# A change to a kernel

A Trainium2 kernel in raw Bass. Each change is traced through the code before it is run; then its result is given, and at the end why.

## The inputs

From the reference program:

~~~python
kernel_name = 'mk_seq_preln_d1_jaxref_r8_fa7e70'
_drawn_inputs = setup_inputs
def setup_inputs(seed: int=0):
    np.random.seed(seed)
    _w = jnp.asarray
    def _L0_attn_setup():
        import jax, jax.numpy as jnp
        import numpy as np
        D = 128
        H = 16
        DH = D // H
        B, N = (4, 128)
        key = jax.random.key(seed)
        k0, k1, k2 = jax.random.split(key, 3)
        x = jax.random.normal(k0, (B, N, D), jnp.float32)
        Wkqv = jax.random.normal(k1, (H, D, 2 * D + DH), jnp.float32) * 0.02
        bkqv = jnp.zeros((H, 2 * D + DH), jnp.float32)
        Wp = jax.random.normal(k2, (D, D), jnp.float32) * 0.02
        bp = jnp.zeros((D,), jnp.float32)
        return {'x': x, 'Wkqv': Wkqv, 'bkqv': bkqv, 'Wp': Wp, 'bp': bp}
    _L0_attn_in = _L0_attn_setup()
    def _L0_ffn_setup():
        import jax, jax.numpy as jnp
        import numpy as np
        B, S, H = (2, 256, 128)
        E_ROUTED = 8
        TOP_K = 2
        I = 256
        key = jax.random.key(seed)
        ks = jax.random.split(key, 9)
        s = 0.02
        return {'x': jax.random.normal(ks[0], (B, S, H), dtype=jnp.float32), 'shared_gate': jax.random.normal(ks[1], (I, H), dtype=jnp.float32) * s, 'shared_up': jax.random.normal(ks[2], (I, H), dtype=jnp.float32) * s, 'shared_down': jax.random.normal(ks[3], (H, I), dtype=jnp.float32) * s, 'gate_w': jax.random.normal(ks[4], (E_ROUTED, H, I), dtype=jnp.float32) * s, 'up_w': jax.random.normal(ks[5], (E_ROUTED, H, I), dtype=jnp.float32) * s, 'down_w': jax.random.normal(ks[6], (E_ROUTED, I, H), dtype=jnp.float32) * s, 'router_w': jax.random.normal(ks[7], (E_ROUTED, H), dtype=jnp.float32) * s, 'routing_bias': jnp.zeros((E_ROUTED,), dtype=jnp.float32)}
    _L0_ffn_in = _L0_ffn_setup()
    _d = {'L0_attn_x': _L0_attn_in['x'], 'L0_attn_Wkqv': _L0_attn_in['Wkqv'], 'L0_attn_bkqv': _L0_attn_in['bkqv'], 'L0_attn_Wp': _L0_attn_in['Wp'], 'L0_attn_bp': _L0_attn_in['bp'], 'L0_ffn_shared_gate': _L0_ffn_in['shared_gate'], 'L0_ffn_shared_up': _L0_ffn_in['shared_up'], 'L0_ffn_shared_down': _L0_ffn_in['shared_down'], 'L0_ffn_gate_w': _L0_ffn_in['gate_w'], 'L0_ffn_up_w': _L0_ffn_in['up_w'], 'L0_ffn_down_w': _L0_ffn_in['down_w'], 'L0_ffn_router_w': _L0_ffn_in['router_w'], 'L0_ffn_routing_bias': _L0_ffn_in['routing_bias']}
    _x0 = _d['L0_attn_x']
    _d['L0_attn_x'] = jax.random.normal(jax.random.fold_in(jax.random.key(seed), 1), (8, 512, 128), dtype=_x0.dtype)
    del _x0
    return _d
def setup_inputs(seed=0):
    import zlib
    import numpy as np
    out = dict(_drawn_inputs(seed))
    spreads = {'L0_attn_bkqv': (0.0, 0.351), 'L0_attn_bp': (0.0, 0.1), 'L0_ffn_routing_bias': (0.0, 0.8)}
    factors = {'L0_attn_Wkqv': 8.0,
     'L0_ffn_shared_gate': 6.671,
     'L0_ffn_shared_up': 6.474,
     'L0_ffn_shared_down': 6.428,
     'L0_ffn_gate_w': 8.0,
     'L0_ffn_up_w': 8.0,
     'L0_ffn_down_w': 8.0,
     'L0_ffn_router_w': 8.0}
    for name, (base, spread) in spreads.items():
        noise = np.random.default_rng([zlib.crc32(name.encode()), seed]).standard_normal(out[name].shape)
        drawn = base * np.exp(spread * noise) if base else spread * noise
        out[name] = jnp.asarray(drawn.astype(out[name].dtype))
    for name, factor in factors.items():
        out[name] = (out[name] * factor).astype(out[name].dtype)
    return out
~~~

## The kernel

This version passes the check below. Parts that the changes do not touch are left out, as marked.

~~~python
import concourse.bass as bass
from concourse import mybir
import numpy as np
from contextlib import ExitStack
F32 = mybir.dt.float32
F32R = mybir.dt.float32r
BF16 = mybir.dt.bfloat16
F16 = mybir.dt.float16
I32 = mybir.dt.int32
ALU = mybir.AluOpType
ACT = mybir.ActivationFunctionType
AX = mybir.AxisListType
P = 128
B, N, D = 8, 512, 128
H, DH = 16, 8
E, I = 8, 256
TB = N // P
TOK = B * N
TILES = B * TB
# ... lines 20 to 24 left out
EW = 2 * I + 2 * D
KINDS = 3
ROOTS = (B - 1) * TB + H + 1
FIRST_HEADS = 2
XN_RING = 6
# ... lines 30 to 36 stand in the diff
EX_BATCHES = 4
EX_TILES = EX_BATCHES * TB
CHUNK = P // E
# ... lines 40 to 49 stand in the diff
RSQRT_MAGIC = float(0x5F3759DF)
def f(ap):
# ... lines 52 to 57 left out
def tiles(nc, ctx):
    return lambda name, shape, dtype: ctx.enter_context(nc.sbuf_tensor(name, shape, dtype))
# ... lines 60 to 65 left out
class Chain:
    def __init__(self, eng, sem, turn, per):
        self.eng, self.sem, self.base, self.n, self.per = eng, sem, turn * (per or 0), 0, per
    def link(self, ins):
        ins.then_inc(self.sem, 1)
        self.n += 1
        self.eng.wait_ge(self.sem, self.base + self.n)
    def end(self):
# ... lines 74 to 83 left out
    link(nc.vector.scalar_tensor_tensor(out=t, in0=y, scalar=0.25 ** step, in1=v, op0=ALU.mult, op1=ALU.mult))
    if step < RSQRT_STEPS - 1:
        nc.vector.scalar_tensor_tensor(out=v, in0=t, scalar=-3.0, in1=v, op0=ALU.add, op1=ALU.mult)
    link(nc.vector.scalar_tensor_tensor(out=y, in0=t, scalar=-3.0, in1=y, op0=ALU.add, op1=ALU.mult))
# ... lines 88 to 91 left out
    link(nc.vector.tensor_scalar(y, y, RSQRT_END, None, ALU.mult))
class Mem:
# ... lines 94 to 101 stand in the diff
        self.c_dram = nc.dram_tensor("c_dram", (B * H * TB, P), F16, kind="Internal").ap()
        sb = nc.alloc_sbuf_tensor
        self.ident = sb("ident", [P, P], F32)
        self.bp_bc = sb("bp_bc", [P, D], F32)
        self.rb_bc = sb("rb_bc", [P, E], F32)
        self.order = sb("order", [P, E], F32)
        self.x_sb = sb("x_sb", [P, TILES, D], F32)
        self.stats = sb("stats", [P, TILES, 2], F32)
        self.rstd = sb("rstd", [P, TILES], F32)
        self.wp = sb("wp", [P, D], F32)
        self.rwh = sb("rwh", [P, E], F16)
        self.rwl = sb("rwl", [P, E], F16)
        self.inv_logit = sb("inv_logit", [P, 1], F32)
        self.xh = sb("xh", [P, TOK], F16)
        self.xl = sb("xl", [P, TOK], F16)
        self.shared_raw = self.xl[:, 2 * N:2 * N + 2 * EW].bitcast(F32)
        self.ones = sb("ones", [P, P], F32)
        self.same_head = self.ones
        self.ones16 = sb("ones16", [P, P], F16)
        self.before = sb("before", [P, P], F16)
        self.same_expert = sb("same_expert", [P, E], F32)
        self.earlier = sb("earlier", [P, 2 * CHUNK, E], F16)
        self.full_tiles = sb("full_tiles", [P, FULL], F32)
# ... lines 125 to 130 stand in the diff
        self.inv_gate = sb("inv_gate", [P, 1], F32)
        self.gu_scale = sb("gu_scale", [P, 1], F32)
        self.inv_down = sb("inv_down", [P, 1], F32)
        self.psum = [nc.alloc_psum_tensor(f"bank{i}", [P, 512], F32) for i in range(8)]
    def open_attention(self, nc, ctx):
        sb = tiles(nc, ctx)
# ... lines 137 to 150 left out
        self.rows = sb("rows", [P, HN_RING, TB, 2 * D], F16)
# ... lines 152 to 155 left out
def prepare(nc, m, ctx):
    sb, sem = tiles(nc, ctx), nc.alloc_semaphore
# ... lines 158 to 185 left out
    with nc.Block() as block:
        @block.sync
        def _(sp):
# ... lines 189 to 210 left out
        def _(act):
# ... lines 212 to 235 left out
        def _(pool):
# ... lines 237 to 258 left out
            nc.gpsimd.memset(m.lower_experts[:, :, :], float(WIDE)).then_inc(tables, 1)
            nc.gpsimd.iota(m.steps[:, 0:FULL], pattern=[[WIDE, FULL]], base=0, channel_multiplier=0).then_inc(tables, 1)
# ... lines 261 to 266 stand in the diff
            nc.gpsimd.affine_select(out=m.lower_experts[:, :, :], in_=m.lower_experts[:, :, :], compare_op=ALU.is_gt, fill=0.0, base=0, pattern=[[1, E], [-1, E]], channel_multiplier=0)
            nc.gpsimd.tensor_copy(m.full_tiles[:, :], m.steps[:, 0:FULL])
            nc.gpsimd.tensor_copy(m.tile_start[:, :], m.steps[:, FULL:FULL + WORD])
            nc.gpsimd.tensor_copy(m.earlier[:, :, :], m.same_expert[:, :].unsqueeze(1).to_broadcast([P, 2 * CHUNK, E])).then_inc(tables, 1)
            pool.wait_ge(tables, 5)
            in_order = m.earlier[:, 0:P // E, :]
            nc.gpsimd.affine_select(out=in_order, in_=in_order, compare_op=ALU.is_gt, fill=0.0, base=0, pattern=[[E, P // E], [0, E]], channel_multiplier=-1).then_inc(tables, 1)
            pool.wait_ge(tables, 6)
        @block.vector
        def _(dve):
            def row_maxima(g):
                dve.wait_ge(m_done, g + 1)
                nc.vector.tensor_reduce(out=row_max[:, seg(g, MG)], in_=m.psum[2 + g][:, :].rearrange("p (h d) -> p h d", h=MG), axis=AX.X, op=ALU.max, apply_absolute_value=True).then_inc(row_max_ready, 1)
# ... lines 280 to 336 left out
        def _(pe):
# ... lines 338 to 371 left out
UNITS = B * H
# ... lines 373 to 376 left out
LAG = 10
LOW_AT = GROUP + 2
PV_AT = GROUP - 1 + LAG + 2
FFN_AT = UNITS + LAG
SORTS = 7
PLACE_LATE = -(-(PV_AT - LOW_AT) // GROUP)
STEPS = {"rinv": 0, "mult": 2, "proj": 4, "stats": 6, "aggr": 6, "newton0": 6, "newton1": 7, "newton2": 7, "norm": 8, "split": 10, "logits": 15}
# ... lines 384 to 393 stand in the diff
    if (name, b) == ("logits", B - 2):
        return first_step(b) + LATE_LOGITS
    return first_step(b) + (STEPS if b < B - 1 else LAST_STEPS)[name]
def part_step_at(name, g):
    return first_step(SORTED[g][1] // TB - 1) + PART_STEPS[g].get(name, NEVER)
# ... lines 399 to 401 left out
    return next((b for b in range(B) if step_at(name, b) == t), None)
def late_at(name, t):
    return step_at(name, B - 1) == t
def part_at(name, t):
    return next((g for g in range(len(SORTED)) if part_step_at(name, g) == t), None)
# ... lines 407 to 421 left out
ZERO_AT, ZERO_EVERY, ZERO_TILES = 12, 3, 13
# ... lines 423 to 430 left out
def turns_before(t):
    return sum(1 for at, _, _ in T_USES if at < t)
def weighed_before(t):
# ... lines 434 to 444 stand in the diff
        self.whole = quad is None
# ... lines 446 to 467 stand in the diff
first_down = [min(FFN_AT + u + LATE for u, unit in enumerate(units) if unit.job == j and unit.finishes) for j in range(len(jobs))]
job_bank = []
for j in range(len(jobs)):
# ... lines 471 to 477 stand in the diff
def downs_by(u):
    return sum(1 for unit in units[:u + 1] if unit.finishes)
def downs_that_read(u):
# ... lines 481 to 492 stand in the diff
            slots[g, i] = at // 6
            at += 3 if at < 6 * FFN_AT else 4
    return slots
SEND_SLOT = plan_sends()
def sends_at(t):
    return [(g, t0 + i // 2, i % 2) for g, (t0, t1) in enumerate(SPLITS) for i in range(2 * (t1 - t0)) if SEND_SLOT[g, i] == t]
def plan_fetches():
# ... lines 500 to 509 stand in the diff
LAST_FETCH = max(FETCH_SLOT.values())
# ... lines 511 to 515 left out
    return sum(1 for kind, _ in jobs[:job + 1] if kind != "quad")
def added_at(b):
    return FFN_AT + LATE + 1 + next(u for u, unit in enumerate(units) if unit.expert == E and unit.batch == b and unit.finishes)
def rows_at(i):
# ... lines 520 to 528 left out
def body(nc, m, ctx):
    sb, sem = tiles(nc, ctx), nc.alloc_semaphore
# ... lines 531 to 533 left out
    def t_bank(t):
        return m.psum[O_BANK if t < FFN_AT else T_BANK]
# ... lines 536 to 554 left out
    wh, wl, rows, xn, xst, m32 = m.wh, m.wl, m.rows, m.xn, m.xst, m.m32
# ... lines 556 to 565 left out
    mixed = sb("mixed", [P, TB, E], F32)
    MOST = max(t1 - t0 for t0, t1 in SPLITS)
# ... lines 568 to 588 stand in the diff
    guh, gul = qh[:, 0:GU_RING, :], qh[:, GU_RING:2 * GU_RING, :]
    yst = ql[:, 0:2 * X_RING, :].rearrange("p r n -> p (r n)").bitcast(F32).rearrange("p (r n) -> p r n", n=N)
    def yg(t):
        return p_sb[t // 5][:, t % 5 * 2 * D:(t % 5 + 1) * 2 * D].rearrange("p (k d) -> p k d", k=2)
# ... lines 593 to 610 left out
    rows_sent = [sem(f"rows_sent{b}") for b in range(B)]
# ... lines 612 to 622 stand in the diff
            def load_weights(e):
                sp.dma_start(wraw[e % 2][:, 0:I], m.gate_w[e, :, :]).then_inc(w_loaded[e % 2], 16)
                sp.dma_start(wraw[e % 2][:, I:2 * I], m.up_w[e, :, :]).then_inc(w_loaded[e % 2], 16)
                sp.dma_start(wraw[e % 2][:, 2 * I:EW].rearrange("p (k d) -> p k d", k=2), m.down_w[e, :, :].rearrange("(k p) d -> p k d", p=P)).then_inc(w_loaded[e % 2], 16)
# ... lines 627 to 684 left out
            sp.wait_ge(low_placed, 16 * GROUPS)
# ... lines 686 to 702 stand in the diff
                sp.wait_ge(y_taken, taken_after(b))
# ... lines 704 to 706 left out
        def _(pool):
# ... lines 708 to 716 left out
            for t in range(SLOTS):
# ... lines 718 to 765 left out
                for g, i, k in sends_at(t):
                    if (i, k) == (SPLITS[g][0], 0):
                        pool.wait_ge(place_ready, g + 1)
# ... lines 769 to 788 stand in the diff
            def project(u):
# ... lines 790 to 881 left out
            def after_attention(t):
# ... lines 883 to 917 left out
                if (g := part_at("count", t)) is not None:
                    turn("count", g)
                    pe.wait_ge(picked_ready, g + 1)
                    for c, (t0, t1) in enumerate(CHUNKS[g]):
                        last = nc.tensor.matmul(t_bank(t)[0:(t1 - t0) * E, c * P:(c + 1) * P], picked[:, t0:t1, :].rearrange("p t e -> p (t e)"), m.ones16[:, :], start=True, stop=True)
# ... lines 923 to 949 stand in the diff
                nc.tensor.matmul(out, hi, x_h, start=True, stop=False)
                nc.tensor.matmul(out, hi, x_l, start=False, stop=False)
                return nc.tensor.matmul(out, lo, x_h, start=False, stop=True)
            def up(u):
# ... lines 954 to 970 left out
                else:
                    quad = unit.quad
# ... lines 973 to 999 left out
            def down(u):
# ... lines 1001 to 1013 left out
                for a in range(unit.n):
                    part = lambda gs, k: gs[:, u % GU_RING, k * WIDE + a * P:k * WIDE + (a + 1) * P]
                    last = down_tile(bank, (unit.a + a) * D, lambda k: part(guh, k), lambda k: part(gul, k), lambda w, k: w[:, bass.ds(row + (2 * I + k * D), D)])
                last.then_inc(y_done, 1)
            for t in range(SLOTS):
                if t < UNITS:
                    project(t)
                if (g := group_at(t, LOW_AT)) is not None:
                    pe.wait_ge(max_ready, 3 * GROUP * (g + 1))
                    turn("low", g)
                    nc.tensor.transpose(t_bank(t)[:, 0:P], low[g % 2][:, :], m.ident[:, :]).then_inc(t_filled, 1)
# ... lines 1025 to 1034 left out
                for k in range(3):
                    if 0 <= t - LAG < UNITS:
                        score(t - LAG, k)
# ... lines 1038 to 1045 stand in the diff
                    down(u - LATE)
                if t >= FFN_AT:
                    after_attention(t)
        @block.scalar
        def _(act):
            def split_rows(t):
                if (b := batch_at("split", t)) is not None:
# ... lines 1053 to 1055 left out
                    if b >= HN_RING:
                        act.wait_ge(rows_sent[b - HN_RING], 16 * 2 * TB)
                        act.wait_ge(x_stored, 16 * (b - HN_RING + 1))
                    nc.scalar.activation(rows[:, b % HN_RING, :, 0:D], hn[:, :, :], ACT.Copy, scale=LIFT).then_inc(xh_ready, 1)
            for t in range(SLOTS):
# ... lines 1061 to 1102 left out
                if (g := group_at(t, PV_AT)) is not None:
                    act.wait_ge(oT_ready, g + 1)
# ... lines 1105 to 1112 stand in the diff
                    act.wait_ge(v_done, B)
                    act.wait_ge(al_ready, B - 1)
                    nc.scalar.activation(wh[:, E * EW + k * I:E * EW + (k + 1) * I], m.shared_raw[:, k * I:(k + 1) * I], ACT.Copy, scale=m.w_scale[:, k:k + 1]).then_inc(wh_ready, 1)
                if (i := next((i for i in range(E * KINDS) if w_split_at(i) == t), None)) is not None:
                    e, k = divmod(i, KINDS)
                    act.wait_ge(w_loaded[e % 2], 48 * (E // 2 + e // 2 + 1))
                    nc.scalar.activation(wh[:, e * EW + k * I:e * EW + (k + 1) * I], wraw[e % 2][:, k * I:(k + 1) * I], ACT.Copy, scale=m.w_scale[:, k:k + 1]).then_inc(wh_ready, 1)
                u = t - FFN_AT
                if (unit := unit_at(u - LATE - 1)) and unit.quad and unit.last_of_job:
                    quad, q = unit.quad, unit.quad.q
                    act.wait_ge(y_done, downs_by(u - LATE - 1))
                    if q >= X_RING:
                        act.wait_ge(ys_stored[q % X_RING], 16 * (q // X_RING))
                    nc.scalar.activation(yst[:, q % X_RING, 0:quad.n * D], m.psum[YB[job_bank[unit.job]]][:, 0:quad.n * D], ACT.Copy).then_inc(yst_ready, 1)
# ... lines 1127 to 1135 left out
                    nc.scalar.activation(guh[:, v % GU_RING, 0:unit.width], gu[:, v % DEEP, 0:unit.width], ACT.Copy).then_inc(guh_ready, 1)
# ... lines 1137 to 1143 stand in the diff
                    nc.scalar.activation(xh[:, seg(B - 1, N)], t_bank(t)[:, :], ACT.Copy, scale=LIFT).then_inc(late_xh_ready, 1)
                if t >= FFN_AT:
# ... lines 1146 to 1153 left out
        def _(dve):
            w_links = Chain(dve, w_chain, 0, None)
            post = Chain(dve, post_chain, 0, None)
            sort = Chain(dve, sort_chain, 0, None)
            def take_products(t):
                if late_at("spread", t):
                    dve.wait_ge(t_filled, T_TURN["spread", 0] + 1)
                    dve.wait_ge(late_o_placed, 16)
                    nc.vector.tensor_tensor(onT[:, :], o_all[:, :], t_bank(t)[:, :], ALU.mult).then_inc(t_taken, 1)
                if (b := batch_at("proj", t)) is not None:
# ... lines 1164 to 1166 left out
                    nc.vector.tensor_tensor(x, t_bank(t)[:, :].rearrange("p (t d) -> p t d", t=TB), x, ALU.add).then_inc(t_taken, 1)
                if (b := batch_at("logits", t)) is not None:
# ... lines 1169 to 1171 left out
                    nc.vector.scalar_tensor_tensor(out=lg[:, b % 2, :, :], in0=t_bank(t)[:, 0:TB * E].rearrange("p (t e) -> p t e", e=E), scalar=m.inv_logit[:, :],
# ... lines 1173 to 1182 stand in the diff
                    n = len(CHUNKS[g]) * P + E
                    nc.vector.tensor_copy(ranks[:, 0:n], t_bank(t)[:, 0:n]).then_inc(t_taken, 1)
                if late_at("late_copy", t):
# ... lines 1186 to 1188 left out
                    nc.vector.scalar_tensor_tensor(out=xl[:, seg(B - 1, N)], in0=t_bank(t)[:, :], scalar=LIFT, in1=xh[:, seg(B - 1, N)], op0=ALU.mult, op1=ALU.subtract).then_inc(t_taken, 1)
                if (b := batch_at("split", t)) is not None:
                    dve.wait_ge(xh_ready, b + 1)
                    nc.vector.scalar_tensor_tensor(out=rows[:, b % HN_RING, :, D:2 * D], in0=hn[:, :, :], scalar=LIFT, in1=rows[:, b % HN_RING, :, 0:D], op0=ALU.mult, op1=ALU.subtract).then_inc(xl_ready, 1)
            def attend(t):
                if t < UNITS:
# ... lines 1195 to 1197 left out
                    nc.vector.tensor_tensor(ql[:, t % RING, :], m.psum[Q_BANK][:, :], qh[:, t % RING, :], ALU.subtract).then_inc(ql_ready, 1)
# ... lines 1199 to 1307 left out
            def send_rows(t):
                c = sort
                for g, k in sorts_at(t):
                    t0, t1 = SORTED[g]
                    T = t1 - t0
# ... lines 1313 to 1318 left out
                    else:
                        r, stage = divmod(k - 1, 3)
                        src, s_ = (p_, x)[r], sel[:, r, 0:T, :]
                        best, first = top[:, 2 * r, t0:t1], top[:, 2 * r + 1, t0:t1]
# ... lines 1323 to 1328 left out
                        else:
# ... lines 1330 to 1332 left out
                            elif g < PARTS:
                                nc.vector.tensor_tensor(picked[:, t0:t1, :], sel[:, 0, 0:T, :], s_, ALU.add).then_inc(picked_ready, 1)
# ... lines 1335 to 1342 left out
                if part_at("mix", t) is not None:
                    for k in range(2):
# ... lines 1345 to 1363 stand in the diff
                    for k in range(2):
                        last = nc.vector.tensor_tensor(sel[:, k, 0:T, :], sel[:, k, 0:T, :], slot_of[:, 0:T, :], ALU.mult)
                    c.link(last)
                    for k in range(2):
# ... lines 1368 to 1380 stand in the diff
            def combine(i):
# ... lines 1382 to 1393 left out
            def feed_forward(u):
                if (unit := unit_at(u - LATE - 1)) and unit.whole and unit.finishes:
                    b, y = unit.batch, m.psum[YB[job_bank[unit.job]]]
                    dve.wait_ge(y_done, downs_by(u - LATE - 1))
# ... lines 1398 to 1457 left out
def kernel(**inputs):
# ... lines 1459 to 1462 left out
    for name, short in _INS.items():
        a = np.ascontiguousarray(inputs[name])
        arrays[f"in_{short}"] = a
        io.append(nc.dram_tensor(f"in_{short}", a.shape, mybir.dt.from_np(a.dtype), kind="ExternalInput").ap())
    io.append(nc.dram_tensor("out", (B, N, D), F32, kind="ExternalOutput").ap())
    io.append(nc.dram_tensor("w_dram", (TILES * E, P), F32, kind="Internal").ap())
# ... lines 1469 to 1471 left out
~~~

## The check

Each version is built for the chip and then run in the instruction-level simulator with its race detector on. The run must end, and the outputs must be finite and agree with the reference within bounds. A version can fail by a data race, a semaphore race, a deadlock, NaN or inf, wrong values, a read of memory that it has not written, or a refusal by the build. The simulator fills memory that was never written with NaN and refuses most reads of bytes that still belong to an earlier tile. The race detector takes semaphore waits and drains, with what follows from them, as order. Queue order serves between TensorE's matmuls and transposes, except in the row-tile case below; on another engine it does not order a compute instruction's write after an earlier compute instruction's read, whatever the distance. It also counts as data races, when nothing orders them, two engines on one PSUM bank and 32-partition quadrant, reads included; two matmuls from different row tiles of one tiling mode into one bank and quadrant; and two Pool instructions in which different Q7 cores both read or both write the same 16 partitions, the cores being counted from each operand's start partition. A wait on an engine's compute instruction covers its earlier compute instructions. Most reads of SBUF or PSUM bytes last written under another tensor's name are refused, padding included.

## Change 1, to the kernel above

~~~diff
--- before.py
+++ after.py
@@ -30,7 +30,7 @@
 HN_RING = 6
 W_BOUND = 4096.0
 GU_BOUND = 32.0 / W_BOUND ** 2
-SPLITS = ((0, 16), (16, 28))
+SPLITS = ((0, 16), (16, 24), (24, 28))
 PARTS = len(SPLITS)
 ROUTED = SPLITS[-1][1]
 SORTED = SPLITS + ((ROUTED, TILES),)
@@ -40,10 +40,14 @@
 CHUNKS = tuple(tuple((t, min(t + CHUNK, t1)) for t in range(t0, t1, CHUNK)) for t0, t1 in SPLITS)
 WORD = 8
 WIDE = 2 * P
-SLOT_PAIRS = tuple(2 * (t1 - t0) * P // WIDE + E - 1 for t0, t1 in SPLITS)
-SLOT_TILES = tuple(2 * n for n in SLOT_PAIRS)
+PAIRS_BY = tuple(2 * t1 * P // WIDE + E - 1 for _, t1 in SPLITS)
+PAIRS = PAIRS_BY[-1]
+SLOT_TILES = 2 * PAIRS
 FULL = max(t1 - t0 for t0, t1 in SPLITS) * P // WIDE
-WORDS = tuple(-(-n // WORD) for n in SLOT_PAIRS)
+WORDS = -(-PAIRS // WORD)
+REGIONS = PARTS + 1
+FULL_QUADS = (2 * SPLITS[0][1] * P // WIDE - (E - 1)) // 2
+assert 2 * FULL_QUADS <= WORD
 SCALE = float(D) ** -0.5
 EPS = 1e-5
 MASKED = -1e30
@@ -94,8 +98,8 @@
     def __init__(self, nc, io):
         (self.x, self.Wkqv, self.bkqv, self.Wp, self.bp, self.shared_gate, self.shared_up, self.shared_down, self.gate_w,
          self.up_w, self.down_w, self.router_w, self.routing_bias, self.out, self.w_dram) = io
-        self.xs_dram = [nc.dram_tensor(f"xs_dram{g}", (n * P, 2 * D), F16, kind="Internal").ap() for g, n in enumerate(SLOT_TILES)]
-        self.ys_dram = [nc.dram_tensor(f"ys_dram{g}", (n * P, D), F32, kind="Internal").ap() for g, n in enumerate(SLOT_TILES)]
+        self.xs_dram = nc.dram_tensor("xs_dram", (SLOT_TILES * P, 2 * D), F16, kind="Internal").ap()
+        self.ys_dram = nc.dram_tensor("ys_dram", (SLOT_TILES * P, D), F32, kind="Internal").ap()
         self.o_dram = nc.dram_tensor("o_dram", (B * H // 4 * P, N), F32, kind="Internal").ap()
         self.r_dram = nc.dram_tensor("r_dram", (B * P, N // DH), F32, kind="Internal").ap()
         self.x_dram = nc.dram_tensor("x_dram", (TOK, 2 * D), F16, kind="Internal").ap()
@@ -125,6 +129,7 @@
         self.lower_experts = sb("lower_experts", [P, E, E], F32)
         self.tile_start = sb("tile_start", [P, WORD], F32)
         self.octal = sb("octal", [P, WORD], F32)
+        self.signs = sb("signs", [P, REGIONS, E], F32)
         self.steps = sb("steps", [P, FULL + WORD], I32)
         self.w_max = sb("w_max", [P, E + 1, KINDS], F32)
         self.w_scale = sb("w_scale", [P, KINDS], F32)
@@ -261,6 +266,9 @@
             nc.gpsimd.iota(m.steps[:, FULL:FULL + WORD], pattern=[[WIDE, WORD]], base=0, channel_multiplier=WIDE * WORD).then_inc(tables, 1)
             for i in range(WORD):
                 nc.gpsimd.memset(m.octal[:, i:i + 1], float(E ** i))
+            nc.gpsimd.memset(m.signs[:, :, 1:E], 1.0)
+            nc.gpsimd.memset(m.signs[:, 0, 0:1], 0.0)
+            nc.gpsimd.memset(m.signs[:, 1:REGIONS, 0], 1.0 - E)
             pool.wait_ge(tables, 4)
             pool.wait_ge(same_expert_ready, 1)
             nc.gpsimd.affine_select(out=m.before[:, :], in_=m.ones16[:, :], compare_op=ALU.is_gt, fill=0.0, base=0, pattern=[[1, P]], channel_multiplier=-1)
@@ -384,10 +392,11 @@
 LATE_LOGITS = 16
 NEVER = 10 ** 6
 LAST_STEPS = {"gather": 1, "rinv": 2, "spread": 4, "mult": NEVER, "proj": 7, "stats": 8, "aggr": 9, "newton0": 10, "newton1": 10, "newton2": 11, "norm": 11, "late": 13, "late_copy": 14, "logits": 16, "exp": 17, "split": NEVER}
-PART_STEPS = ({"sort": 18, "weigh": 22, "count": 23, "rank": 27, "place": 27, "expert": 30, "send": 28},
-              {"sort": 18, "weigh": 30, "count": 22, "rank": 24, "place": 25, "expert": 26, "send": 26},
+PART_STEPS = ({"sort": 18, "weigh": 22, "count": 23, "rank": 27, "base": 28, "slots": 29, "place": 29, "next": 30, "expert": 31, "send": 30},
+              {"sort": 18, "weigh": 22, "count": 23, "rank": 27, "base": 27, "slots": 28, "place": 28, "next": 29, "send": 29},
+              {"sort": 18, "weigh": 30, "count": 22, "rank": 24, "base": 24, "slots": 25, "place": 25, "expert": 26, "send": 26},
               {"sort": 18, "weigh": 20, "mix": 21})
-SORT_LATE = (0, 0, 0, 1, 2, 3, 4), (0, 0, 1, 1, 2, 2, 3), (0, 0, 0, 0, 1, 1, 1)
+SORT_LATE = (0, 0, 0, 1, 2, 3, 4), (0, 0, 0, 1, 2, 3, 4), (0, 0, 1, 1, 2, 2, 3), (0, 0, 0, 0, 1, 1, 1)
 def first_step(b):
     return PV_AT + H - GROUP + 2 + H * b
 def step_at(name, b):
@@ -434,11 +443,12 @@
     return sum(1 for g in range(GROUPS) if PV_AT + GROUP * g < t)
 assert not any(group_at(at, PV_AT) is not None for at, _, _ in T_USES if at < FFN_AT)
 X_RING, GU_RING, LATE, DEEP = 4, 6, 4, 3
-ORDER = ("part", 0), ("dense", B - 1), ("part", 1), ("shared", tuple(range(B)))
+QUADS = -(-SLOT_TILES // 4)
+ORDER = ("quads", (0, FULL_QUADS)), ("shared", (0, 1, 2, 3, 4, 5)), ("quads", (FULL_QUADS, QUADS)), ("shared", (6,)), ("dense", B - 1), ("shared", (7,))
 QUIET = 2
 class Quad:
-    def __init__(self, q, part, first, n):
-        self.q, self.part, self.first, self.n, self.rows = q, part, first, n, slice(first * P, (first + n) * P)
+    def __init__(self, q, n):
+        self.q, self.first, self.n, self.rows = q, 4 * q, n, slice(4 * q * P, (4 * q + n) * P)
 class Unit:
     def __init__(self, batch, expert, half, quad, a, n, job):
         self.batch, self.expert, self.half, self.quad, self.a, self.n, self.job = batch, expert, half, quad, a, n, job
@@ -446,22 +456,20 @@
         self.width = N if self.whole else n * WIDE
         self.finishes = half == 1 if self.whole else True
         self.last_of_job = half == 1 if self.whole else a + n == quad.n
-quads, units, jobs, part_begins, part_ends = [], [], [], [], []
+quads, units, jobs = [], [], []
 for kind, n in ORDER:
-    if kind != "part":
+    if kind != "quads":
         for b, e in ([(b, E) for b in n] if kind == "shared" else [(n, e) for e in range(E)]):
             for half in range(2):
                 units.append(Unit(b, e, half, None, 0, 0, len(jobs)))
             jobs.append((kind, (b, e)))
     else:
-        part_begins.append(len(units))
-        for first in range(0, SLOT_TILES[n], 4):
-            quad = Quad(len(quads), n, first, min(4, SLOT_TILES[n] - first))
+        for q in range(*n):
+            quad = Quad(q, min(4, SLOT_TILES - 4 * q))
             quads.append(quad)
             for a in range(0, quad.n, 2):
                 units.append(Unit(None, None, None, quad, a, 2, len(jobs)))
             jobs.append(("quad", quad.q))
-        part_ends.append(len(units))
 UNITS_F = len(units)
 quad_ends = [max(u + 1 for u, unit in enumerate(units) if unit.quad is quad) for quad in quads]
 T_LAST = max(t for t, _, _ in T_USES)
@@ -471,7 +479,9 @@
     job_bank.append(0 if first_down[j] <= T_LAST + 1 else 1 - job_bank[-1])
 before_job = [max((i for i in range(j) if job_bank[i] == job_bank[j]), default=None) for j in range(len(jobs))]
 SLOTS = FFN_AT + UNITS_F + LATE + 4
-FETCH_AT = tuple(FFN_AT + end + LATE + 3 for end in part_ends)
+QUADS_BY = tuple(-(-2 * n // 4) for n in PAIRS_BY)
+FETCH_AT = tuple(FFN_AT + quad_ends[n - 1] + LATE + 3 for n in QUADS_BY)
+word_units = [next(u for u, unit in enumerate(units) if unit.quad and 2 * unit.quad.q + unit.a // 2 == WORD * w) for w in range(WORDS)]
 COMBINE_LATE = 5
 def unit_at(u):
     return units[u] if 0 <= u < UNITS_F else None
@@ -481,12 +491,12 @@
     while not units[u].finishes:
         u += 1
     return downs_by(u)
-def stores_before(part, k):
-    return sum(1 for quad in quads if quad.part <= part and quad.q % X_RING == k)
+def stores_before(n, k):
+    return sum(1 for q in range(n) if q % X_RING == k)
 def plan_sends():
-    slots = {}
+    slots, at = {}, 0
     for g, (t0, t1) in enumerate(SPLITS):
-        at = 6 * part_step_at("send", g)
+        at = max(at, 6 * part_step_at("send", g))
         for i in range(2 * (t1 - t0)):
             while at < 6 * FFN_AT and (FFN_AT - at // 6 <= QUIET or any(step_at("norm", b) == at // 6 for b in range(B))):
                 at += 1
@@ -500,10 +510,10 @@
     slots, x = {}, 0
     for g, (t0, t1) in enumerate(SPLITS):
         for i in range(2 * t0, 2 * t1):
-            x = max(x, -(-FETCH_AT[g] * 3 // 2))
-            while sends_at(x * 2 // 3):
+            x = max(x, -(-FETCH_AT[g] * 5 // 3))
+            while sends_at(x * 3 // 5):
                 x += 1
-            slots[i] = x * 2 // 3
+            slots[i] = x * 3 // 5
             x += 1
     return slots
 FETCH_SLOT = plan_fetches()
@@ -568,21 +578,27 @@
     pr = sb("pr", [P, MOST, E], F32)
     eq = sb("eq", [P, MOST, E], F32)
     picked = sb("picked", [P, TILES, E], F16)
-    totals = sb("totals", [P, sum(len(c) for c in CHUNKS), P], F16)
+    totals = sb("totals", [P, len(CHUNKS[0]), P], F16)
     above = sb("above", [P, E, FULL], F32)
     n_tiles = sb("n_tiles", [P, E], F32)
     stacked = sb("stacked", [P, E, E], F32)
-    first_slot = sb("first_slot", [P, PARTS, E], F32)
+    regions = sb("regions", [P, REGIONS, E], F32)
+    room = sb("room", [P, E], F32)
+    excess = sb("excess", [P, E], F32)
+    jump = sb("jump", [P, E], F32)
+    over = sb("over", [P, E], F32)
+    open_at = sb("open_at", [P, E], F32)
+    base = sb("base", [P, 1], F32)
     slot_of = eq
     slot = sb("slot", [P, 2, MOST], F32)
-    passed = sb("passed", [P, WORD, E - 1], F32)
     expert_of = sb("expert_of", [P, WORD], F32)
-    word = sb("word", [P, PARTS], F32)
+    word = sb("word", [P, 2], F32)
     sel = sb("sel", [P, 2, MOST, E], F32)
+    passed = sel[:, :, :, :].rearrange("p k t e -> p (k t e)").rearrange("p (i c) -> p i c", i=WORD)
     top = sb("top", [P, 4, TILES], F32)
     ranks = sb("ranks", [P, len(CHUNKS[0]) * P + E], F32)
     place = sb("place", [P, 2, TILES], I32)
-    tile_expert = sb("tile_expert", [P, PARTS], I32)
+    tile_expert = sb("tile_expert", [P, 2], I32)
     weight = sb("weight", [P, 2, TILES], F32)
     xsh, xsl = (w[:, :, :].rearrange("p h d -> p (h d)").rearrange("p (r n) -> p r n", n=N) for w in (m.mh, m.ml))
     sg, gu = (x[:, 0:2 * DEEP * N].bitcast(F32).rearrange("p (r n) -> p r n", n=N) for x in (m.ah, m.al))
@@ -612,11 +628,9 @@
     xs_loaded = [sem(f"xs_loaded{k}") for k in range(X_RING)]
     ys_stored = [sem(f"ys_stored{k}") for k in range(X_RING)]
     fetched = [sem(f"fetched{b}") for b in range(B)]
-    zero_fills = [(g, first, min(ZERO_TILES, n - first)) for g, n in enumerate(SLOT_TILES) for first in range(0, n, ZERO_TILES)]
+    zero_fills = [(first, min(ZERO_TILES, SLOT_TILES - first)) for first in range(0, SLOT_TILES, ZERO_TILES)]
     max_load_at = [0 if e < 2 else -(-(W_MAX_AT + W_MAX_EVERY * (e - 2) - 3) // GROUP) for e in range(E)]
     split_load_at = [-(-((w_low_at(KINDS * (e - 1) - 1) if e >= 2 else W_SPLIT_AT - 2 * GROUP) - LOW_AT) // GROUP) for e in range(E)]
-    def part_of(b):
-        return next(g for g, (t0, t1) in enumerate(SPLITS) if t0 <= b * TB < t1)
     with nc.Block() as block:
         @block.sync
         def _(sp):
@@ -686,17 +700,18 @@
             sp.wait_ge(q_done, UNITS)
             for quad in quads:
                 q = quad.q
-                if quad.first == 0:
-                    t0, t1 = SPLITS[quad.part]
-                    for b in range(t0 // TB, t1 // TB):
+                if q == 0:
+                    for b in range(SPLITS[0][1] // TB):
                         sp.wait_ge(rows_sent[b], 16 * 2 * TB)
-                if q == X_RING:
+                if q == FULL_QUADS:
                     store_rows(B - 2)
                     turn_rows(B - 2)
+                    for b in range(SPLITS[0][1] // TB, ROUTED // TB):
+                        sp.wait_ge(rows_sent[b], 16 * 2 * TB)
                 if q >= X_RING:
                     sp.wait_ge(gate_up, quad_ends[q - X_RING])
                 for k, x in enumerate((xsh, xsl)):
-                    sp.dma_start_transpose(x[:, q % X_RING, 0:quad.n * P], m.xs_dram[quad.part][quad.rows, k * D:(k + 1) * D]).then_inc(xs_loaded[q % X_RING], 16)
+                    sp.dma_start_transpose(x[:, q % X_RING, 0:quad.n * P], m.xs_dram[quad.rows, k * D:(k + 1) * D]).then_inc(xs_loaded[q % X_RING], 16)
             for b in range(B):
                 if b < B - 1:
                     sp.wait_ge(out_ready, (b + 1) * TB)
@@ -769,20 +784,20 @@
                         pool.wait_ge(zero_filled, 16 * len(zero_fills))
                     if k == 0 and t > FFN_AT:
                         pool.wait_ge(gate_up, min(t - FFN_AT, UNITS_F))
-                    nc.gpsimd.indirect_dma_start(out=m.xs_dram[g], out_offset=bass.IndirectOffsetOnAxis(ap=place[:, k, i:i + 1], axis=0),
+                    nc.gpsimd.indirect_dma_start(out=m.xs_dram, out_offset=bass.IndirectOffsetOnAxis(ap=place[:, k, i:i + 1], axis=0),
                                                  in_=rows[:, i // TB % HN_RING, i % TB, :], in_offset=None).then_inc(rows_sent[i // TB], 16)
                 for g, i, k in fetches_at(t):
                     if (i, k) == (SPLITS[g][0], 0):
                         for r in range(X_RING):
-                            pool.wait_ge(ys_stored[r], 16 * stores_before(g, r))
+                            pool.wait_ge(ys_stored[r], 16 * stores_before(QUADS_BY[g], r))
                         pool.wait_ge(pv_done, GROUPS)
                     if k == 0 and t - FFN_AT <= UNITS_F:
                         pool.wait_ge(gate_up, t - FFN_AT)
-                    nc.gpsimd.indirect_dma_start(out=yg(i)[:, k, :], out_offset=None, in_=m.ys_dram[g],
+                    nc.gpsimd.indirect_dma_start(out=yg(i)[:, k, :], out_offset=None, in_=m.ys_dram[0:min(4 * QUADS_BY[g], SLOT_TILES) * P, :],
                                                  in_offset=bass.IndirectOffsetOnAxis(ap=place[:, k, i:i + 1], axis=0)).then_inc(fetched[i // TB], 16)
             for t in range(SLOTS, LAST_FETCH + 1):
                 for g, i, k in fetches_at(t):
-                    nc.gpsimd.indirect_dma_start(out=yg(i)[:, k, :], out_offset=None, in_=m.ys_dram[g],
+                    nc.gpsimd.indirect_dma_start(out=yg(i)[:, k, :], out_offset=None, in_=m.ys_dram[0:min(4 * QUADS_BY[g], SLOT_TILES) * P, :],
                                                  in_offset=bass.IndirectOffsetOnAxis(ap=place[:, k, i:i + 1], axis=0)).then_inc(fetched[i // TB], 16)
         @block.tensor
         def _(pe):
@@ -923,27 +938,26 @@
                     last.then_inc(t_filled, 1)
                 if (g := part_at("rank", t)) is not None:
                     turn("rank", g)
-                    base = sum(len(c) for c in CHUNKS[:g])
                     rows = [(t1 - t0) * E for t0, t1 in CHUNKS[g]]
                     for c, (t0, t1) in enumerate(CHUNKS[g]):
                         rank = t_bank(t)[:, c * P:c * P + rows[c]]
                         for d in range(c):
-                            nc.tensor.matmul(rank, totals[0:rows[d], base + d, :], m.earlier[0:rows[d], CHUNK:CHUNK + t1 - t0, :].rearrange("p t e -> p (t e)"), start=(d == 0), stop=False)
-                        nc.tensor.matmul(rank, totals[0:rows[c], base + c, :], m.earlier[0:rows[c], 0:t1 - t0, :].rearrange("p t e -> p (t e)"), start=(c == 0), stop=False)
+                            nc.tensor.matmul(rank, totals[0:rows[d], d, :], m.earlier[0:rows[d], CHUNK:CHUNK + t1 - t0, :].rearrange("p t e -> p (t e)"), start=(d == 0), stop=False)
+                        nc.tensor.matmul(rank, totals[0:rows[c], c, :], m.earlier[0:rows[c], 0:t1 - t0, :].rearrange("p t e -> p (t e)"), start=(c == 0), stop=False)
                         nc.tensor.matmul(rank, m.before[:, :], picked[:, t0:t1, :].rearrange("p t e -> p (t e)"), start=False, stop=True)
                     at = len(rows) * P
                     for c in range(len(rows)):
-                        last = nc.tensor.matmul(t_bank(t)[:, at:at + E], totals[0:rows[c], base + c, :], m.earlier[0:rows[c], CHUNK, :], start=(c == 0), stop=(c == len(rows) - 1))
+                        last = nc.tensor.matmul(t_bank(t)[:, at:at + E], totals[0:rows[c], c, :], m.earlier[0:rows[c], CHUNK, :], start=(c == 0), stop=(c == len(rows) - 1))
                     last.then_inc(t_filled, 1)
             words, rows_at = {}, {}
-            def load_words(g):
-                pe.wait_ge(experts_known, g + 1)
-                for w in range(WORDS[g]):
-                    words[g, w] = pe.value_load(tile_expert[w:w + 1, g:g + 1], min_val=0, max_val=E ** WORD - 1)
+            def load_word(w):
+                column = 0 if w == 0 else 1
+                pe.wait_ge(experts_known, column + 1)
+                words[w] = pe.value_load(tile_expert[w:w + 1, column:column + 1], min_val=0, max_val=E ** WORD - 1)
             def tile_row(quad, a):
                 if (quad.q, a) not in rows_at:
                     w, i = divmod((quad.first + a) // 2, WORD)
-                    rows_at[quad.q, a] = pe.snap((words[quad.part, w] >> (3 * i)) & (E - 1), min_val=0, max_val=E - 1) * EW
+                    rows_at[quad.q, a] = pe.snap((words[w] >> (3 * i)) & (E - 1), min_val=0, max_val=E - 1) * EW
                 return rows_at[quad.q, a]
             def three(bank, at, hi, lo, x_h, x_l):
                 out = bank[:, at:at + x_h.shape[-1]]
@@ -1038,8 +1052,9 @@
                     if 0 <= t - 1 < UNITS:
                         score_for_max(t - 1, k)
                 u = t - FFN_AT
-                if u in (part_begins[g] - 3 for g in range(PARTS)):
-                    load_words([begin - 3 for begin in part_begins].index(u))
+                for w in range(WORDS):
+                    if u == word_units[w] - 2:
+                        load_word(w)
                 if unit_at(u):
                     up(u)
                 if (unit := unit_at(u - LATE)) and unit.finishes:
@@ -1105,8 +1120,8 @@
                     act.dma_start(m.o_dram[g * P:(g + 1) * P, :], oT[g % 2][:, :]).then_inc(o_stored[g % 2], 16)
                 i, r = divmod(t - ZERO_AT, ZERO_EVERY)
                 if r == 0 and 0 <= i < len(zero_fills):
-                    g, first, some = zero_fills[i]
-                    act.dma_start(m.xs_dram[g][first * P:(first + some) * P, :].rearrange("(j p) d -> p j d", p=P),
+                    first, some = zero_fills[i]
+                    act.dma_start(m.xs_dram[first * P:(first + some) * P, :].rearrange("(j p) d -> p j d", p=P),
                                   m.causal[:, 0:D].bitcast(F16).unsqueeze(1).to_broadcast([P, some, 2 * D])).then_inc(zero_filled, 16)
                 if 0 <= (k := t - W_SHARED_AT) < KINDS:
                     act.wait_ge(scales_ready, 1)
@@ -1137,7 +1152,7 @@
                 if (unit := unit_at(u - LATE - 2)) and unit.quad and unit.last_of_job:
                     quad, q = unit.quad, unit.quad.q
                     act.wait_ge(yst_ready, q + 1)
-                    act.dma_start(m.ys_dram[quad.part][quad.rows, :].rearrange("(j p) d -> p j d", p=P), yst[:, q % X_RING, 0:quad.n * D].rearrange("p (j d) -> p j d", d=D)).then_inc(ys_stored[q % X_RING], 16)
+                    act.dma_start(m.ys_dram[quad.rows, :].rearrange("(j p) d -> p j d", p=P), yst[:, q % X_RING, 0:quad.n * D].rearrange("p (j d) -> p j d", d=D)).then_inc(ys_stored[q % X_RING], 16)
                 if late_at("late_copy", t):
                     act.wait_ge(t_filled, T_TURN["late", 0] + 1)
                     act.wait_ge(wl_ready, KINDS * (E + 1))
@@ -1173,10 +1188,9 @@
                                                    in1=m.rb_bc[:, :].unsqueeze(1).to_broadcast([P, TB, E]), op0=ALU.mult, op1=ALU.add).then_inc(t_taken, 1)
                 if (g := part_at("count", t)) is not None:
                     dve.wait_ge(t_filled, T_TURN["count", g] + 1)
-                    base = sum(len(c) for c in CHUNKS[:g])
                     for i, (t0, t1) in enumerate(CHUNKS[g]):
                         n = (t1 - t0) * E
-                        last = nc.vector.tensor_copy(totals[0:n, base + i, :], t_bank(t)[0:n, i * P:(i + 1) * P])
+                        last = nc.vector.tensor_copy(totals[0:n, i, :], t_bank(t)[0:n, i * P:(i + 1) * P])
                     last.then_inc(t_taken, 1)
                 if (g := part_at("rank", t)) is not None:
                     dve.wait_ge(t_filled, T_TURN["rank", g] + 1)
@@ -1345,19 +1359,39 @@
                         last = nc.vector.tensor_tensor(sel[:, k, 0:TB, :], sel[:, k, 0:TB, :], weight[:, k, ROUTED:TILES].unsqueeze(2).to_broadcast([P, TB, E]), ALU.mult)
                     c.link(last)
                     nc.vector.tensor_tensor(mixed[:, :, :], sel[:, 0, 0:TB, :], sel[:, 1, 0:TB, :], ALU.add).then_inc(mixed_ready, 1)
+                def new_tiles(wanted, shift):
+                    c.link(nc.vector.scalar_tensor_tensor(out=above[:, :, :], in0=wanted.unsqueeze(2).to_broadcast([P, E, FULL]), scalar=shift,
+                                                          in1=m.full_tiles[:, :].unsqueeze(1).to_broadcast([P, E, FULL]), op0=ALU.add, op1=ALU.is_gt))
+                    c.link(nc.vector.tensor_reduce(out=n_tiles[:, :], in_=above[:, :, :], axis=AX.X, op=ALU.add))
+                    c.link(nc.vector.tensor_tensor(stacked[:, :, :], n_tiles[:, :].unsqueeze(1).to_broadcast([P, E, E]), m.lower_experts[:, :, :], ALU.mult))
+                def counts(g):
+                    at = len(CHUNKS[g]) * P
+                    return ranks[:, at:at + E]
+                def opened(g):
+                    return regions[:, 0, :] if g == 0 else open_at[:, :]
                 if (g := part_at("rank", t)) is not None:
                     dve.wait_ge(t_taken, T_TURN["rank", g] + 1)
-                    counts_at = len(CHUNKS[g]) * P
-                    c.link(nc.vector.tensor_tensor(above[:, :, :], ranks[:, counts_at:counts_at + E].unsqueeze(2).to_broadcast([P, E, FULL]),
-                                                   m.full_tiles[:, :].unsqueeze(1).to_broadcast([P, E, FULL]), ALU.is_gt))
-                    c.link(nc.vector.tensor_reduce(out=n_tiles[:, :], in_=above[:, :, :], axis=AX.X, op=ALU.add))
-                    c.link(nc.vector.tensor_tensor(stacked[:, :, :], n_tiles[:, :].unsqueeze(1).to_broadcast([P, E, E]), m.lower_experts[:, :, :], ALU.mult))
-                    c.link(nc.vector.tensor_reduce(out=first_slot[:, g, :], in_=stacked[:, :, :], axis=AX.X, op=ALU.add))
-                    for i, (t0, t1) in enumerate(CHUNKS[g]):
-                        T, at = t1 - t0, t0 - SPLITS[g][0]
-                        last = nc.vector.tensor_tensor(slot_of[:, at:at + T, :], ranks[:, i * P:i * P + T * E].rearrange("p (t e) -> p t e", e=E),
-                                                       first_slot[:, g, :].unsqueeze(1).to_broadcast([P, T, E]), ALU.add)
-                    c.link(last)
+                    if g == 0:
+                        new_tiles(counts(g), 1.0 - WIDE)
+                        c.link(nc.vector.tensor_reduce(out=regions[:, 0, :], in_=stacked[:, :, :], axis=AX.X, op=ALU.add))
+                        c.link(nc.vector.tensor_scalar(room[:, :], n_tiles[:, :], float(WIDE), None, ALU.mult))
+                        c.link(nc.vector.tensor_tensor(base[:, :], regions[:, 0, E - 1:E], room[:, E - 1:E], ALU.add))
+                if (g := part_at("base", t)) is not None:
+                    c.link(nc.vector.tensor_tensor(excess[:, :], counts(g), room[:, :], ALU.subtract))
+                    new_tiles(excess[:, :], 0.0)
+                    c.link(nc.vector.tensor_reduce(out=jump[:, :], in_=stacked[:, :, :], axis=AX.X, op=ALU.add))
+                    c.link(nc.vector.tensor_scalar(regions[:, g + 1, :], jump[:, :], base[:, 0:1], None, ALU.add))
+                    c.link(nc.vector.tensor_tensor(jump[:, :], regions[:, g + 1, :], room[:, :], ALU.subtract))
+                    c.link(nc.vector.tensor_tensor(jump[:, :], jump[:, :], opened(g), ALU.subtract))
+                if (g := part_at("slots", t)) is not None:
+                    t0, t1 = SPLITS[g]
+                    T = t1 - t0
+                    rank = ranks[:, 0:T * E].rearrange("p (t e) -> p t e", e=E)
+                    far, s_ = pr[:, 0:T, :], slot_of[:, 0:T, :]
+                    nc.vector.tensor_tensor(s_, rank, opened(g).unsqueeze(1).to_broadcast([P, T, E]), ALU.add)
+                    c.link(nc.vector.tensor_tensor(far, rank, room[:, :].unsqueeze(1).to_broadcast([P, T, E]), ALU.is_ge))
+                    c.link(nc.vector.tensor_tensor(far, far, jump[:, :].unsqueeze(1).to_broadcast([P, T, E]), ALU.mult))
+                    c.link(nc.vector.tensor_tensor(s_, s_, far, ALU.add))
                 if (g := part_at("place", t)) is not None:
                     t0, t1 = SPLITS[g]
                     T = t1 - t0
@@ -1368,13 +1402,23 @@
                         last = nc.vector.tensor_reduce(out=slot[:, k, 0:T], in_=sel[:, k, 0:T, :], axis=AX.X, op=ALU.add)
                     c.link(last)
                     nc.vector.tensor_copy(place[:, :, t0:t1], slot[:, :, 0:T]).then_inc(place_ready, 1)
+                if (g := part_at("next", t)) is not None:
+                    nc.vector.scalar_tensor_tensor(out=over[:, :], in0=excess[:, :], scalar=0.0, in1=jump[:, :], op0=ALU.is_ge, op1=ALU.mult)
+                    c.link(nc.vector.tensor_tensor(open_at[:, :], opened(g), counts(g), ALU.add))
+                    nc.vector.scalar_tensor_tensor(out=room[:, :], in0=n_tiles[:, :], scalar=float(WIDE), in1=excess[:, :], op0=ALU.mult, op1=ALU.subtract)
+                    nc.vector.scalar_tensor_tensor(out=base[:, :], in0=n_tiles[:, E - 1:E], scalar=float(WIDE), in1=regions[:, g + 1, E - 1:E], op0=ALU.mult, op1=ALU.add)
+                    c.link(nc.vector.tensor_tensor(open_at[:, :], open_at[:, :], over[:, :], ALU.add))
                 if (g := part_at("expert", t)) is not None:
-                    w = WORDS[g]
-                    c.link(nc.vector.tensor_tensor(passed[0:w, :, :], first_slot[0:w, g, 1:E].unsqueeze(1).to_broadcast([w, WORD, E - 1]), m.tile_start[0:w, :].unsqueeze(2).to_broadcast([w, WORD, E - 1]), ALU.is_le))
-                    c.link(nc.vector.tensor_reduce(out=expert_of[0:w, :], in_=passed[0:w, :, :], axis=AX.X, op=ALU.add))
+                    w, column, many = (1, 0, E) if g == 0 else (WORDS, 1, REGIONS * E)
+                    starts = regions[0:w, :, :].rearrange("p r e -> p (r e)")[:, 0:many]
+                    signs = m.signs[0:w, :, :].rearrange("p r e -> p (r e)")[:, 0:many]
+                    begun = passed[0:w, :, 0:many]
+                    c.link(nc.vector.tensor_tensor(begun, starts.unsqueeze(1).to_broadcast([w, WORD, many]), m.tile_start[0:w, :].unsqueeze(2).to_broadcast([w, WORD, many]), ALU.is_le))
+                    c.link(nc.vector.tensor_tensor(begun, begun, signs.unsqueeze(1).to_broadcast([w, WORD, many]), ALU.mult))
+                    c.link(nc.vector.tensor_reduce(out=expert_of[0:w, :], in_=begun, axis=AX.X, op=ALU.add))
                     c.link(nc.vector.tensor_tensor(expert_of[0:w, :], expert_of[0:w, :], m.octal[0:w, :], ALU.mult))
-                    c.link(nc.vector.tensor_reduce(out=word[0:w, g:g + 1], in_=expert_of[0:w, :], axis=AX.X, op=ALU.add))
-                    nc.vector.tensor_copy(tile_expert[0:w, g:g + 1], word[0:w, g:g + 1]).then_inc(experts_known, 1)
+                    c.link(nc.vector.tensor_reduce(out=word[0:w, column:column + 1], in_=expert_of[0:w, :], axis=AX.X, op=ALU.add))
+                    nc.vector.tensor_copy(tile_expert[0:w, column:column + 1], word[0:w, column:column + 1]).then_inc(experts_known, 1)
             def weigh_rows(i, k):
                 last = nc.vector.scalar_tensor_tensor(out=m.x_sb[:, i, :], in0=yg(i)[:, k, :], scalar=weight[:, k, i:i + 1], in1=m.x_sb[:, i, :], op0=ALU.mult, op1=ALU.add)
                 return last.then_inc(half_added if k == 0 else out_ready, 1)
~~~

### Trace

1. Hunks in order.
- `SPLITS` gets three parts and `CHUNKS` one chunk each. `PAIRS_BY` = 23, 31, 35. `SLOT_TILES` = 70, `WORDS` = 5, `REGIONS` = 4, `FULL_QUADS` = 4.
- `xs_dram` and `ys_dram` become single tensors.
- `signs` is new, with three Pool memsets.
- `PART_STEPS` and `SORT_LATE` gain a row. `ORDER`, `Quad`, `FETCH_AT` and `word_units` are rebuilt.
- `plan_sends` carries `at` across parts, and fetches run 5 per 3 slots.
- `totals` shrinks to one chunk. `regions`, `room`, `excess`, `jump`, `over`, `open_at` and `base` are new, and `passed` becomes a view of `sel`.
- SP waits, Pool scatter and gather, PE word loads, ACT fills and stores, and DVE slot arithmetic follow.

2. Sizes. 2·16·128/256 + 7 = 23, and `FULL` = 8. (16 − 7)//2 = 4, and the assertion reads 8 <= 8. `sel` holds 2·16·8 = 256 floats per partition, and `passed` needs 8·32 = 256. `zero_fills` is 6 entries covering tiles 0..69, so every xs row is written before the scatters' `zero_filled` wait of 96. SBUF growth is small, because the old `passed` and part of `totals` go.

3. Are pairs 0..7 final after part 0? With shift 1 − 256, `above` counts j where count − 255 > 256j, which gives floor(count/256). Of 4096 picks at most 8·255 = 2040 are left over, so at least 9 full pairs exist. Quads 0..3 cover 8. Only part 0 writes those rows, so early loading keeps the right data.

4. Slot arithmetic, part 0. `base` is the end of region 0. `excess` is 0..255 and gives 0 or 1 new pair. `jump` = regions[1] − room − regions[0], so a rank at or above `room` lands at regions[1] + rank − room. In `next`, `open_at` = regions[0] + count + jump, and `room` = 256n − excess.
For part 1 with excess −40: `over` is 0, no pair opens and `room` becomes 40. With excess 0, `over` adds the jump, `room` is 0, and the next part jumps at rank 0 from that same `open_at`. Both are consistent. Each expert holds ceil(total/256) pairs, so the bounds 23, 31 and 35 hold.

5. Expert words. Region 0 has signs 0,1,..,1 and later regions −7,1,..,1. A tile in region 1 gets 7 − 7 plus the later starts passed. An empty region contributes −7 + 7. Results stay in 0..7, and the packed word is below 8^8 = 2^24, exact in fp32. Column 0 reads only `regions` row 0, since `many` is E.

6. Does a DVE result get read before it has landed? `over` is followed by linked `open_at`, and that wait covers it. `room` and `base` are followed by the last link. `s_` is unlinked, but the linked `far` after it covers it. The pointer scalar `base[:, 0:1]` was linked. `jump`'s in-place updates are linked one by one. The ordering is complete for the printed chain.

7. Slots. `first_step(b)` = 29 + 16b if `GROUP` is 4, as the `o_dram` shape implies. Part 0: count 100, rank 104, base 105, place 106, next 107, expert 108. Part 1 (b = 5): count 132, rank 136, slots and place 137, next 138. Part 2 (b = 6): count 147, rank 149, place 150, expert 151. Slots 132 and 136 are 0 mod 4, while PV slots are 3 mod 4, so the assertion on `T_USES` holds.
Sorts of the next part start at 127 and 143, after the previous part's `eq`, `pr` and `sel` uses. Part 2's `weigh` at 155 follows `far` writing `pr`. Its body is left out, so whether it reads `pr` is not shown. The persistent `top` suggests that it need not.

8. Is `totals` overwritten while PE reads it? DVE at count 1 waits `t_filled` for a matmul issued after rank 0's matmuls. The Trainium skill's TensorE page says matmuls complete in program order, so that wait closes the write-after-read. For `ranks`, slot 136 rewrites it after the linked `open_at` and `far` reads of part 0.

9. PE words. `word_units` = 0, 20, 28, 36, 44, and the loads run at u = −2, 18, 26, 34, 42, which is t = 136, 156 and on. `experts_known` reaches 1 at 108 and 2 at 151. Each load precedes its first `tile_row`.

10. Could the queues lock? Units: 0..7 quads, 8..19 shared, 20..46 quads, 47..48 shared, 49..64 dense, 65..66 shared. SP at quad 4 waits `rows_sent[4..6]`. Part 1 sends occupy 138..148 and part 2 sends 151..155, with `gate_up` waits of at most 17. Those units are quads 0..3 or shared, none needing quad 4. No cycle forms. Whether the omitted waits in `up` cover shared batches moved earlier cannot be read here.

11. Gathers. `QUADS_BY` = 12, 16, 18, and `FETCH_AT` = 181, 189, 192. For part 0 each `ys_stored[r]` must reach 48, exactly quads 0..11, and the source is tiles 0..47. ACT waits on each ring semaphore before reusing its `yst` slot, so a later store cannot supply an earlier one's count. Part 2's first gather is at slot 210, below `SLOTS` = 213, so its waits are issued.

12. Scatters against early loads. SP loads quads 0..3 after `rows_sent[0..3]`. Pool scatters part 1 into `out=m.xs_dram` from t = 138, with no `gate_up` wait at that first slot. Nothing orders the two. By address they are disjoint: part 1 starts at `open_at` inside region 1 or later, at or beyond pair 9, and the loads stop at pair 7. A checker that charges an indirect write with its whole declared range would report a DRAM race here. One that uses the actual rows would not. Neither is stated. The passing code has unordered scatters sharing one destination tensor, which leans towards actual rows but does not prove it.

13. New operands. The `signs` memsets are disjoint and all start at partition 0. The new DVE operands start at partition 0 in fp32. The copy of 136 columns from the bank for part 1 includes 64..127 left from earlier uses of the bank. Slot arithmetic reads only 0..63 and 128..135.

14. Weighing. The arithmetic, links, word loads and store counts all close. The riskiest new access is the part 1 scatter into the shared `xs_dram` beside the quad 0..3 loads, closed by `FULL_QUADS` keeping the early loads inside full region 0 pairs. A whole-range view of that write would make it a data race, the leading alternative. The omitted waits for the moved shared units are the second doubt. A pass is forecast.

Verdict before the run: it passes the check (chance of passing: 62 in 100).

### Result

The version passed the check.

## Why change 1 passed

A near version was refused by the build:

~~~text
AssertionError: ran out of SBUF while allocating tensor weight (dt.float32[128, 2, 32]); need 256B, have 24B (base=229320, top=229344)
  line 1515, in kernel: layer(nc, io)
  line 1499, in layer: phase(nc, m, ctx)
  line 602, in body: weight = sb("weight", [P, 2, TILES], F32)
  line 63, in <lambda>: return lambda name, shape, dtype: ctx.enter_context(nc.sbuf_tensor(name, shape, dtype))
~~~

From that version to this one (the hunks that bear on the fault; one other is left out):

~~~diff
--- before.py
+++ after.py
@@ -579,5 +579,5 @@
     eq = sb("eq", [P, MOST, E], F32)
     picked = sb("picked", [P, TILES, E], F16)
-    totals = sb("totals", [P, sum(len(c) for c in CHUNKS), P], F16)
+    totals = sb("totals", [P, len(CHUNKS[0]), P], F16)
     above = sb("above", [P, E, FULL], F32)
     n_tiles = sb("n_tiles", [P, E], F32)
@@ -939,15 +939,14 @@
                 if (g := part_at("rank", t)) is not None:
                     turn("rank", g)
-                    base = sum(len(c) for c in CHUNKS[:g])
                     rows = [(t1 - t0) * E for t0, t1 in CHUNKS[g]]
                     for c, (t0, t1) in enumerate(CHUNKS[g]):
                         rank = t_bank(t)[:, c * P:c * P + rows[c]]
                         for d in range(c):
-                            nc.tensor.matmul(rank, totals[0:rows[d], base + d, :], m.earlier[0:rows[d], CHUNK:CHUNK + t1 - t0, :].rearrange("p t e -> p (t e)"), start=(d == 0), stop=False)
-                        nc.tensor.matmul(rank, totals[0:rows[c], base + c, :], m.earlier[0:rows[c], 0:t1 - t0, :].rearrange("p t e -> p (t e)"), start=(c == 0), stop=False)
+                            nc.tensor.matmul(rank, totals[0:rows[d], d, :], m.earlier[0:rows[d], CHUNK:CHUNK + t1 - t0, :].rearrange("p t e -> p (t e)"), start=(d == 0), stop=False)
+                        nc.tensor.matmul(rank, totals[0:rows[c], c, :], m.earlier[0:rows[c], 0:t1 - t0, :].rearrange("p t e -> p (t e)"), start=(c == 0), stop=False)
                         nc.tensor.matmul(rank, m.before[:, :], picked[:, t0:t1, :].rearrange("p t e -> p (t e)"), start=False, stop=True)
                     at = len(rows) * P
                     for c in range(len(rows)):
-                        last = nc.tensor.matmul(t_bank(t)[:, at:at + E], totals[0:rows[c], base + c, :], m.earlier[0:rows[c], CHUNK, :], start=(c == 0), stop=(c == len(rows) - 1))
+                        last = nc.tensor.matmul(t_bank(t)[:, at:at + E], totals[0:rows[c], c, :], m.earlier[0:rows[c], CHUNK, :], start=(c == 0), stop=(c == len(rows) - 1))
                     last.then_inc(t_filled, 1)
             words, rows_at = {}, {}
@@ -1190,8 +1189,7 @@
                 if (g := part_at("count", t)) is not None:
                     dve.wait_ge(t_filled, T_TURN["count", g] + 1)
-                    base = sum(len(c) for c in CHUNKS[:g])
                     for i, (t0, t1) in enumerate(CHUNKS[g]):
                         n = (t1 - t0) * E
-                        last = nc.vector.tensor_copy(totals[0:n, base + i, :], t_bank(t)[0:n, i * P:(i + 1) * P])
+                        last = nc.vector.tensor_copy(totals[0:n, i, :], t_bank(t)[0:n, i * P:(i + 1) * P])
                     last.then_inc(t_taken, 1)
                 if (g := part_at("rank", t)) is not None:
~~~

The version holds, and the place where it could most easily have broken is SBUF space. The near version's message says `weight` needs 256 B and has 24 B, so it was 232 B short. Its `totals` held `sum(len(c) for c in CHUNKS)` = 3 chunks, 768 B a partition. The line `totals = sb("totals", [P, len(CHUNKS[0]), P], F16)` holds one, 256 B. The 512 B saved leave 280 B after `weight`, by the printed sizes.

Sharing one chunk is sound if no part's counts are overwritten while in use. Part 0 counts at slot 100 and ranks at 104, part 1 at 132 and 136, part 2 at 147 and 149. The next DVE copy into `totals` follows `dve.wait_ge(t_filled, T_TURN["count", g] + 1)`. That increment comes from a count matmul issued after the earlier rank's matmuls, and the Trainium skill's TensorE page says matmuls complete in program order. The indices `base + d` and `base + c` became `d` and `c` on PE, and `base + i` became `i` on DVE.

One other hunk between the two versions is left out, and the near version was refused at build, so what that hunk does is not shown by a run. Early quads stay clear of later scatters because part 0 fills at least 9 pairs and `FULL_QUADS` takes 8.

On a chip. No chip run of this version is shown, and a pass in the simulator leaves that open.

The trace in hindsight. The forecast was right. Steps 3, 8 and 12 carry it: full pairs, reuse of `totals`, disjoint scatters.

Step 2 is false in "SBUF growth is small". New bytes are 128 for `signs`, 64 more for `regions`, 160 for five [P, E] tensors and 4 for `base`, 356 in all. Removed are 224 of `passed` and 256 of `totals`, so the printed sizes shrink by 124 B. The trace never saw how tight space was.

The result settles step 12's doubt: the checker reported no race between the scatters and the early loads. It likewise settles, for the simulator, step 10's omitted waits in `up` and step 7's unseen `weigh` body, both resting on left-out lines.

To carry over. When a change splits work into more parts, add up in bytes each buffer sized by the number of parts. Where one chunk is then shared, find the wait that puts the last read of one part before the next part's write.
